# Transformer block with causal attention and routed plus shared experts

A Trainium2 kernel in raw Bass, and a series of changes to it. Each change is traced through the code, then its result is given.

The kernel normalises two batches of 512 tokens, projects them to queries, keys and values, runs causal attention in eight groups of four heads, and then applies a shared expert and routed experts over 128-token slots. Outside the attention loop, PE fills PSUM banks in the order that `prep_units` and `post_units` list, and ScalarE and VectorE empty them; `Banks` turns each unit name into a bank and into counts for the `filled` and `emptied` waits. Pool builds the constants, computes `rstd` with `pow`, masks the exponentials and moves tokens with indirect DMAs, while SP issues most of the loads and stores. Every order between engines is an explicit semaphore wait, and many operands are split into a high and a low part so that three matmuls keep the precision.

## The inputs

The reference program's inputs, by name, type and shape:

~~~text
L0_attn_x: float32 [2, 512, 256]
L0_attn_Wqkv: float32 [768, 256]
L0_attn_bqkv: float32 [768]
L0_attn_Wout: float32 [256, 256]
L0_attn_bout: float32 [256]
L0_ffn_router_w: float32 [8, 256]
L0_ffn_w_gate_up: float32 [8, 256, 1024]
L0_ffn_w_down: float32 [8, 512, 256]
L0_ffn_shared_gate_up: float32 [256, 1024]
L0_ffn_shared_down: float32 [512, 256]
~~~

## The kernel

This version passes the check below. Parts that the changes do not touch are left out, as marked.

~~~python
from contextlib import ExitStack
import concourse.bass as bass
from concourse import mybir
ALU = mybir.AluOpType
ACT = mybir.ActivationFunctionType
AX = mybir.AxisListType
F32 = mybir.dt.float32
F32R = mybir.dt.float32r
BF16 = mybir.dt.bfloat16
U32 = mybir.dt.uint32
PE_ENGINE = mybir.EngineType.PE
P = 128
NEG = -1e30
EPS = 1e-5
class Banks:
    def __init__(self, units):
        self.names = [n for n, _ in units]
        self.index = {n: i for i, n in enumerate(self.names)}
        self.who = dict(units)
    def bank(self, name):
        return self.index[name] % 8
    def filled(self, name):
        return self.index[name] + 1
    def emptied(self, name, engine):
        return sum(engine in self.who[n] for n in self.names[: self.index[name] + 1])
    def before(self, name):
        i = self.index[name] - 8
        return self.names[i] if i >= 0 else None
def build_block(nc, x, Wqkv, bqkv, Wout, bout, router_w, w_gate_up, w_down, shared_gate_up, shared_down, out):
    NB, S, D = x.shape
    H, HD = 16, 16
    NT = NB * S // P
    TB = S // P
    KC = D // P
    E, _, F2 = w_gate_up.shape
    F = F2 // 2
    FC = F // P
    SLOTS = NT + E - 1
    NG = 4
    SCALE = float(HD) ** -0.5
    assert (D, HD, S, TB, KC, E, F) == (256, 16, 512, 4, 2, 8, 512)
    ctx = ExitStack()
    with ctx:
        def sem(name):
            return ctx.enter_context(nc.semaphore(name))
        BASE = 16512
        KB = 1024
        def at(name, shape, dt, offset):
            return nc.alloc_sbuf_tensor_at(name, shape, dt, offset=BASE + offset)
# ... lines 50 to 91 left out
        def little(name, shape, dt, size):
            t = at(name, shape, dt, small[0])
            n = size
            for k in shape[1:]:
                n *= k
            small[0] += (n + 31) // 32 * 32
            return t
# ... lines 99 to 140 left out
        ps = ctx.enter_context(nc.psum_tensor("ps", [P, 8, 512], F32))
# ... lines 142 to 145 left out
        xs_dram = nc.dram_tensor("xs_dram", (SLOTS * P, D), F32).ap()
        y_dram = nc.dram_tensor("y_dram", (SLOTS * P, D), F32).ap()
        x_loaded = [sem(f"x_loaded{b}") for b in range(NB)]
        w_loaded = sem("w_loaded")
        bias_loaded = sem("bias_loaded")
        bo_loaded = sem("bo_loaded")
        wgu_loaded = sem("wgu_loaded")
# ... lines 153 to 156 left out
        dve_step = sem("dve_step")
        consts_ready = sem("consts_ready")
        rconsts_ready = sem("rconsts_ready")
        zero_ready = sem("zero_ready")
        var_ready = sem("var_ready")
        rstd_ready = sem("rstd_ready")
        norm_ready = sem("norm_ready")
        prep_filled = sem("prep_filled")
        prep_act = sem("prep_act")
        prep_dve = sem("prep_dve")
# ... lines 167 to 197 left out
        out_stored = sem("out_stored")
        prep_units = [(f"W{i}", "AD") for i in range(3)] + [("WO", "AD"), ("RW", "AD")]
        for b in range(NB):
            prep_units += [(f"X{b}{kc}", "AD") for kc in range(KC)]
            prep_units += [(f"QK{b}{mt}", "AD") for mt in range(4)]
            prep_units += [(f"V{b}{i}", "D") for i in range(2)]
            for p in range(8):
                prep_units += [(f"SQ{b}{p}", "D"), (f"SK{b}{p}", "A")]
        prep = Banks(prep_units)
        post_units = []
        for b in range(NB):
# ... lines 209 to 218 left out
        post_units += [("xt0", "A"), ("g0", "A"), ("u0", "D"), ("xt1", "A")]
        for s in range(SLOTS):
            if s + 1 < SLOTS:
                post_units += [(f"g{s + 1}", "A")]
            post_units += [(f"ht{s}", "D")]
            if s + 2 < SLOTS:
                post_units += [(f"xt{s + 2}", "A")]
            if s + 1 < SLOTS:
                post_units += [(f"u{s + 1}", "D")]
            post_units += [(f"dn{s}", "A")]
        post = Banks(post_units)
        GROUPS = NB * NG
        M_BANKS = 12
        def m_plan():
            return [([0], 3), ([1], 3), ([2], 3), ([3], 3), ([0], 2), ([1], 2), ([2], 2), ([3], 2),
                    ([0, 2], 1), ([1, 3], 1), ([0, 2], 0), ([1, 3], 0)]
        def st_plan(u):
            if u < 2:
                return [(2 * u + i, 0, i, 0) for i in range(2)]
            if u < 4:
                return [(2 * (u - 2) + i, kt, i, c) for i in range(2) for kt, c in ((3, 0), (1, P))]
            return [(2 * jj + par, 2, par, 256 * jj) for par in range(2) for jj in range(2)]
        def pt_place(j, kt):
            for u in range(5):
                for j2, kt2, i, c in st_plan(u):
                    if (j2, kt2) == (j, kt):
                        return u, 512 * i + c
        MT_ORDER = [2 * (j % 2) + j // 2 for j in range(4)]
        block = ctx.enter_context(nc.Block())
        def row_broadcast(ap, lo, n):
            return bass.AP(tensor=ap.tensor, offset=lo, ap=[[0, P], [1, n]])
        @block.sync
        def _(sp):
            for b in range(NB):
                sp.dma_start(x_sb[:, TB * b:TB * b + TB, :], x[b].rearrange("(t p) d -> p t d", p=P)) \
                    .then_inc(x_loaded[b], 16)
            sp.wait_ge(zero_ready, 1)
            sp.dma_start(xs_dram.rearrange("(s p) d -> p s d", p=P),
                         zero_sb[:, :].unsqueeze(1).to_broadcast([P, SLOTS, D])).then_inc(slots_zeroed, 16)
            sp.wait_ge(prep_filled, len(prep_units))
            sp.wait_ge(prep_dve, prep.emptied("SK17", "D"))
            sp.wait_ge(prep_act, prep.emptied("SK17", "A"))
            sp.wait_ge(slots_zeroed, 16)
            wgu_v = wgu_sb[:, :].rearrange("p (e k n) -> p e k n", e=E, k=KC)
            next_expert = 0
            def load_wgu(n):
                nonlocal next_expert
                for _ in range(n):
                    if next_expert < E:
                        sp.dma_start(wgu_v[:, next_expert, :, :],
                                     w_gate_up[next_expert].rearrange("(k p) n -> p k n", p=P)).then_inc(wgu_loaded, 16)
                        next_expert += 1
            for g in range(GROUPS):
                b, gi = divmod(g, NG)
                sp.wait_ge(mT_act, g + 1)
                sp.wait_ge(mT_dve, g + 1)
                for par in range(2):
                    for row, src in ((48, mT_hi), (49, mT_lo)):
                        r = 64 * par + row
                        dst = q_op[b][r:r + 1, 2 * gi:2 * gi + 2, :].bitcast(F32)
                        sp.dma_start(dst.rearrange("o j (t k) -> o (j t) k", k=P),
                                     src[8 * par:8 * par + 8, :].bitcast(F32)).then_inc(max_placed, 16)
                if g < 6:
                    load_wgu(2)
                if g == 5:
                    sp.wait_ge(st_filled, 5 * NG)
                    sp.dma_start(sgu_raw[:, :, :], shared_gate_up.rearrange("(k p) n -> p k n", p=P)).then_inc(shared_loaded, 16)
                    sp.dma_start(sdn_raw[:, :, :], shared_down.rearrange("(k p) n -> p k n", p=P)).then_inc(shared_loaded, 16)
                    sp.dma_start(bo_bc[:, :], row_broadcast(bout, 0, D)).then_inc(bo_loaded, 16)
            sp.wait_ge(st_filled, 5 * GROUPS)
            wdn_v = wdn_sb[:, :].rearrange("p (e k n) -> p e k n", e=E, k=FC)
            for e in range(E):
                sp.dma_start(wdn_v[:, e, :, :], w_down[e].rearrange("(k p) n -> p k n", p=P)).then_inc(wdn_loaded, 16)
            sp.wait_ge(scattered, 16 * NT)
            def load_slots(s):
                if s >= 3:
                    sp.wait_ge(post_filled, post.filled(f"xt{s - 3}"))
                sp.dma_start(xin[:, s % 3, :], xs_dram[s * P:s * P + P, :]).then_inc(xin_loaded[s % 3], 16)
            for s in range(3):
                load_slots(s)
            for s in range(SLOTS):
                sp.wait_ge(post_act, post.emptied(f"dn{s}", "A"))
                sp.dma_start(y_dram[s * P:s * P + P, :], ysl[:, s % 2, :]).then_inc(y_stored[s % 2], 16)
                if s + 3 < SLOTS:
                    load_slots(s + 3)
            for t in range(NT):
                b, i = divmod(t, TB)
                sp.wait_ge(final_ready, t + 1)
                sp.dma_start(out[b, i * P:i * P + P, :], x_sb[:, t, :]).then_inc(out_stored, 16)
            sp.wait_ge(out_stored, 16 * NT)
        @block.gpsimd
        def _(pool):
            steps = 0
            def step(ins):
                nonlocal steps
                steps += 1
                ins.then_inc(pool_step, 1)
            step(pool.memset(ident[:, :], 0.0))
            step(pool.memset(mhalf[:, :], -0.5))
            pool.memset(zero_sb[:, :], 0.0).then_inc(zero_ready, 1)
            pool.wait_ge(pool_step, steps)
            step(pool.affine_select(out=ident[:, :], in_=ident[:, :], compare_op=ALU.not_equal, fill=1.0,
                                    base=0, pattern=[[-1, P]], channel_multiplier=1))
            pool.wait_ge(pool_step, steps)
            pool.memset(k_ones[:, :], 0.0).then_inc(consts_ready, 1)
            def rstd_of(n, tiles):
                pool.wait_ge(var_ready, n + 1)
                pool.tensor_tensor(rstd[:, tiles], var_e[:, tiles], mhalf[:, tiles], ALU.pow).then_inc(rstd_ready, 1)
            rstd_of(0, slice(0, TB))
            step(pool.memset(sel[:, :, :, :].bitcast(F32), 0.0))
            step(pool.memset(mask2[:, :, :], 0.0))
            step(pool.memset(ident_b[:, :], 0.0))
            step(pool.memset(v_sb[:, :, :, 16:32], 1.0))
            pool.wait_ge(pool_step, steps)
            sel_v = sel[:, :, :, :].rearrange("p m h (r x) -> p m (h r) x", r=2)
            for m, part in ((0, 0), (0, 2), (1, 1), (2, 0), (2, 1), (3, 2)):
                view = sel_v[:, m, :, 16 * part:16 * part + 16]
                step(pool.affine_select(out=view, in_=view.bitcast(F32), compare_op=ALU.not_equal, fill=1.0,
                                        base=0, pattern=[[-16, 8], [-1, 16]], channel_multiplier=1))
            step(pool.affine_select(out=ident_b[:, :], in_=ident_b[:, :], compare_op=ALU.not_equal, fill=1.0,
                                    base=0, pattern=[[-1, P]], channel_multiplier=1))
            step(pool.affine_select(out=mask2[:, :, :], in_=mask2[:, :, :], compare_op=ALU.is_ge, fill=NEG,
                                    base=0, pattern=[[0, 2], [-1, P]], channel_multiplier=1))
            for r, op in ((48, ALU.not_equal), (49, ALU.not_equal), (112, ALU.not_equal), (113, ALU.not_equal)):
                pool.wait_ge(pool_step, steps)
                step(pool.affine_select(out=k_ones[:, :], in_=k_ones[:, :], compare_op=op, fill=1.0,
                                        base=-r, pattern=[[0, 1]], channel_multiplier=1))
            pool.wait_ge(pool_step, steps)
            pool.memset(rmax[:, :, :], 0.0).then_inc(consts_ready, 1)
            rstd_of(1, slice(TB, 2 * TB))
            def causal(g, u):
                pool.wait_ge(exp_done, 5 * g + u + 1)
                if u < 2:
                    view = pT[:, u, :].rearrange("p (i c) -> p i c", i=2)[:, :, 0:P]
                    pattern = [[0, 2], [1, P]]
                elif u < 4:
                    view = pT[:, u, :].rearrange("p (i c) -> p i c", i=2)[:, :, 0:2 * P]
                    pattern = [[0, 2], [0, 2], [1, P]]
                else:
                    view = pT[:, u, :].rearrange("p (i c) -> p i c", i=4)[:, :, 0:P]
                    pattern = [[0, 4], [1, P]]
                pool.affine_select(out=view, in_=view, compare_op=ALU.is_ge, fill=0.0, base=0,
                                   pattern=pattern, channel_multiplier=-1).then_inc(causal_done, 1)
            def shared_lo(n):
                for c in n:
                    pool.wait_ge(sh_hi, c + 1)
                    if c < 4:
                        k, half = divmod(c, 2)
                        o, r, h = (w[:, k, 512 * half:512 * half + 512] for w in (sgu_lo, sgu_raw, sgu_hi))
                    else:
                        o, r, h = (w[:, 2 * (c - 4):2 * (c - 4) + 2, :] for w in (sdn_lo, sdn_raw, sdn_hi))
                    pool.tensor_tensor(o, r, h.bitcast(F32), ALU.subtract).then_inc(sh_lo, 1)
# ... lines 371 to 388 left out
            for n in range(2, 2 + 2 * NB):
                b = (n - 2) % NB
                rstd_of(n, slice(TB * b, TB * b + TB))
            pool.wait_ge(slots_zeroed, 16)
            pool.wait_ge(pos_ready, 1)
            for t in range(NT):
                pool.wait_ge(gated_ready, t + 1)
                pool.indirect_dma_start(xs_dram, bass.IndirectOffsetOnAxis(pos_u[:, t:t + 1], 0),
                                        tok_sb[:, t, :], None).then_inc(scattered, 16)
            pool.wait_ge(y_stored[0], 16 * ((SLOTS + 1) // 2))
            pool.wait_ge(y_stored[1], 16 * (SLOTS // 2))
            for t in range(NT):
                pool.indirect_dma_start(yg_sb[:, t, :], None, y_dram,
                                        bass.IndirectOffsetOnAxis(pos_u[:, t:t + 1], 0)).then_inc(y_gathered[t], 16)
            for n in range(2 + 2 * NB, 2 + 2 * NB + NT // 2):
                t = 2 * (n - 2 - 2 * NB)
                rstd_of(n, slice(t, t + 2))
        @block.scalar
        def _(act):
            act.dma_start(wqkv_raw[:, :, :], Wqkv.rearrange("(r p) d -> p r d", p=P)).then_inc(w_loaded, 16)
            act.dma_start(wout_raw[:, :, :], Wout.rearrange("(r p) d -> p r d", p=P)).then_inc(w_loaded, 16)
            act.dma_start(rw_sb[0:E, :], router_w).then_inc(w_loaded, 16)
            act.dma_start(bqk_raw[0:4, :], bqkv[0:2 * D].rearrange("(m p) -> m p", p=P)).then_inc(w_loaded, 16)
            act.dma_start(bv_bc[:, :], row_broadcast(bqkv, 2 * D, D)).then_inc(bias_loaded, 16)
            def prep_unit(name, out_ap, in_ap, **kw):
                act.wait_ge(prep_filled, prep.filled(name))
                act.activation(out_ap, in_ap, ACT.Identity if kw else ACT.Copy, **kw).then_inc(prep_act, 1)
            wT_f = wT_hi[:, :, :].rearrange("p k n -> p (k n)")
            for i in range(3):
                prep_unit(f"W{i}", wT_f[:, 512 * i:512 * i + 512], ps[:, prep.bank(f"W{i}"), :])
            prep_unit("WO", woT_hi[:, :, :].rearrange("p k n -> p (k n)"), ps[:, prep.bank("WO"), :])
            act.wait_ge(prep_filled, prep.filled("RW"))
            act.activation(bqk[:, :], ps[:, prep.bank("RW"), KC * E:KC * E + 4], ACT.Copy).then_inc(bias_loaded, 1)
            prep_unit("RW", rwT_hi[:, :, :].rearrange("p k n -> p (k n)"), ps[:, prep.bank("RW"), 0:KC * E])
            act.wait_ge(bias_loaded, 17)
            for b in range(NB):
                for kc in range(KC):
                    prep_unit(f"X{b}{kc}", tT_hi[:, kc, S * b:S * b + S], ps[:, prep.bank(f"X{b}{kc}"), :])
                for mt in range(4):
                    prep_unit(f"QK{b}{mt}", qk_hi[:, mt, :], ps[:, prep.bank(f"QK{b}{mt}"), :], bias=bqk[:, mt:mt + 1])
                act.wait_ge(consts_ready, 2)
                for p in range(8):
                    prep_unit(f"SK{b}{p}", k_op[b][:, p, :], ps[:, prep.bank(f"SK{b}{p}"), :], bias=k_ones[:, 0:1])
            def exps(g, u):
                n = 5 * g + u
                act.wait_ge(st_filled, n + 1)
                if g >= 1:
                    act.wait_ge(pv_done, 3 * (g - 1) + (1, 1, 2, 2, 3)[u])
                act.activation(pT[:, u, :], st_ps[n % 2].rearrange("p i c -> p (i c)"), ACT.Exp, scale=SCALE) \
                    .then_inc(exp_done, 1)
            def oT_copy(g):
                act.wait_ge(pv_done, 3 * g + 3)
                if g >= 2:
                    act.wait_ge(o_filled, g - 1)
                act.activation(oT_sb[:, g % 2, :], o_ps, ACT.Copy).then_inc(oT_copied, 1)
            def max_hi(g):
                act.wait_ge(mT_filled, g + 1)
                if g >= 1:
                    act.wait_ge(max_placed, 64 * g)
                act.activation(mT_hi[:, :], t_ps[0:16, 0:P], ACT.Copy, scale=-1.0).then_inc(mT_act, 1)
            def shared_hi(cs):
                for c in cs:
                    act.wait_ge(shared_loaded, 32)
                    if c < 4:
                        k, half = divmod(c, 2)
                        o, r = (w[:, k, 512 * half:512 * half + 512] for w in (sgu_hi, sgu_raw))
                    else:
                        o, r = (w[:, 2 * (c - 4):2 * (c - 4) + 2, :] for w in (sdn_hi, sdn_raw))
                    act.activation(o, r, ACT.Copy).then_inc(sh_hi, 1)
            for s in range(GROUPS + 3):
                if 0 <= s - 2 < GROUPS:
# ... lines 460 to 471 left out
                if s == 9:
                    shared_hi([4, 5])
            def post_unit(name, out_ap, in_ap, func=ACT.Copy):
                act.wait_ge(post_filled, post.filled(name))
                return act.activation(out_ap, in_ap, func).then_inc(post_act, 1)
            for b in range(NB):
                for kc in range(KC):
                    post_unit(f"A{b}{kc}", tT_hi[:, kc, S * b:S * b + S], ps[:, post.bank(f"A{b}{kc}"), :])
            def shared_hidden(b, ft):
                post_unit(f"G{b}{ft}", silu_sb[:, ft % 2, :], ps[:, post.bank(f"G{b}{ft}"), :], ACT.Silu)
            def shared_hidden_hi(b, ft):
                act.wait_ge(post_dve, post.emptied(f"U{b}{ft}", "D"))
                if b == 1:
                    act.wait_ge(post_filled, post.filled("DN01"))
                act.activation(hT_hi[:, ft, :], h_sb[:, ft % 2, :], ACT.Copy).then_inc(hT_hi_ready, 1)
            for b in range(NB):
                for kc in range(KC):
# ... lines 489 to 500 left out
                for i in range(2):
                    name = f"DN{b}{i}"
                    post_unit(name, ysh_sb[:, TB * b + 2 * i:TB * b + 2 * i + 2, :].rearrange("p t d -> p (t d)"),
                              ps[:, post.bank(name), :])
            def slot_xT(s):
                if s >= 2:
                    act.wait_ge(post_filled, post.filled(f"u{s - 2}"))
                post_unit(f"xt{s}", xinT[:, s % 2, :, :].rearrange("p k t -> p (k t)"),
                          ps[:, post.bank(f"xt{s}"), 0:KC * P])
            def slot_silu(s):
                if s >= 2:
                    act.wait_ge(post_dve, post.emptied(f"u{s - 2}", "D"))
                else:
                    act.wait_ge(post_dve, post.emptied(f"U1{FC - 2 + s}", "D"))
                post_unit(f"g{s}", silu_sb[:, s % 2, :], ps[:, post.bank(f"g{s}"), :], ACT.Silu)
            slot_xT(0)
            slot_silu(0)
            slot_xT(1)
            for s in range(SLOTS):
                if s + 1 < SLOTS:
                    slot_silu(s + 1)
                if s + 2 < SLOTS:
                    slot_xT(s + 2)
                if s >= 2:
# ... lines 525 to 527 left out
        def _(dve):
            steps = 0
            def step(ins):
                nonlocal steps
                steps += 1
                return ins.then_inc(dve_step, 1)
            def settle():
                dve.wait_ge(dve_step, steps)
            norms = 0
            def norm_stats(src, tiles):
                nonlocal norms
                for t in tiles:
                    step(dve.bn_stats(stats[:, t, :], src[:, t, :]))
                settle()
                for t in tiles:
                    step(dve.bn_aggr(mv[:, t, :], stats[:, t, :]))
                settle()
                lo, hi = tiles[0], tiles[-1] + 1
                dve.tensor_scalar(var_e[:, lo:hi], mv[:, lo:hi, 1], EPS, None, ALU.add).then_inc(var_ready, 1)
                norms += 1
            def norm_apply(dst, src, t):
                return dve.tensor_scalar(dst[:, t, :], src[:, t, :], mv[:, t, 0:1], rstd[:, t:t + 1],
                                         ALU.subtract, ALU.mult)
            def batch_tiles(b):
                return list(range(TB * b, TB * b + TB))
            def prep_lo(name, out_ap, hi_ap, n=512):
                dve.wait_ge(prep_act, prep.emptied(name, "A"))
                dve.tensor_tensor(out_ap, ps[:, prep.bank(name), 0:n], hi_ap, ALU.subtract).then_inc(prep_dve, 1)
            def first_norm(b):
                dve.wait_ge(x_loaded[b], 16)
                norm_stats(x_sb, batch_tiles(b))
                dve.wait_ge(rstd_ready, norms)
                for t in batch_tiles(b):
                    norm_apply(tok_sb, x_sb, t).then_inc(norm_ready, 1)
# ... lines 562 to 568 left out
            prep_lo("RW", rwT_lo[:, :, :].rearrange("p k n -> p (k n)"),
                    rwT_hi[:, :, :].rearrange("p k n -> p (k n)").bitcast(F32), KC * E)
            dve.wait_ge(bias_loaded, 17)
            for b in range(NB):
                for kc in range(KC):
# ... lines 574 to 576 left out
                for mt in range(4):
                    name = f"QK{b}{mt}"
                    dve.wait_ge(prep_act, prep.emptied(name, "A"))
                    dve.scalar_tensor_tensor(out=qk_lo[:, mt, :], in0=ps[:, prep.bank(name), :], scalar=bqk[:, mt:mt + 1],
                                             in1=qk_hi[:, mt, :].bitcast(F32), op0=ALU.add, op1=ALU.subtract) \
                        .then_inc(prep_dve, 1)
                for i in range(2):
                    name = f"V{b}{i}"
                    dve.wait_ge(prep_filled, prep.filled(name))
                    for n in range(2):
                        t = TB * b + 2 * i + n
# ... lines 588 to 591 left out
                for p in range(8):
                    name = f"SQ{b}{p}"
                    dve.wait_ge(prep_filled, prep.filled(name))
                    dve.tensor_copy(q_op[b][:, p, :], ps[:, prep.bank(name), :]).then_inc(prep_dve, 1)
            dve.wait_ge(consts_ready, 2)
            def maxima(g, banks):
                for i in banks:
                    heads, qt = m_plan()[i]
                    n = M_BANKS * g + i
                    w = P * (qt + 1)
                    dve.wait_ge(m_filled, n + 1)
                    if g >= 2:
                        dve.wait_ge(mT_filled, g - 1)
                    c = 4 * MT_ORDER[heads[0]] + qt
                    dve.tensor_reduce(rmax[:, g % 2, c:c + 4 * (len(heads) - 1) + 1:4],
                                      m_ps[n % 2][:, 0:w * len(heads)].rearrange("p (h c) -> p h c", c=w),
                                      AX.X, ALU.max).then_inc(m_reduced, 1)
            def max_lo(g):
                dve.wait_ge(mT_act, g + 1)
                dve.scalar_tensor_tensor(out=mT_lo[:, :], in0=t_ps[0:16, 0:P], scalar=-1.0,
                                         in1=mT_hi[:, :].bitcast(F32), op0=ALU.mult, op1=ALU.subtract) \
                    .then_inc(mT_dve, 1)
            def normalise(g):
                b, gi = divmod(g, NG)
                dve.wait_ge(o_filled, g + 1)
                blocks = t_ps.rearrange("p (q j c) -> p q j c", q=TB, j=4)
                settle()
                step(dve.reciprocal(orec[:, :].rearrange("p (q j) -> p q j", j=4), blocks[:, :, :, HD]))
                settle()
                dst = tok_sb[:, TB * b:TB * b + TB, 64 * gi:64 * gi + 64].rearrange("p q (j d) -> p q j d", d=HD)
                dve.tensor_tensor(dst, blocks[:, :, :, 0:HD],
                                  orec[:, :].rearrange("p (q j) -> p q j", j=4).unsqueeze(3).to_broadcast([P, TB, 4, HD]),
                                  ALU.mult).then_inc(o_normed, 1)
# ... lines 625 to 634 left out
            for b in range(NB):
# ... lines 636 to 640 left out
                for i in range(2):
                    name = f"OP{b}{i}"
                    t = TB * b + 2 * i
                    dve.wait_ge(post_filled, post.filled(name))
                    dve.tensor_tensor(tok_sb[:, t:t + 2, :], ps[:, post.bank(name), :].rearrange("p (t d) -> p t d", t=2),
                                      bo_bc[:, :].unsqueeze(1).to_broadcast([P, 2, D]), ALU.add).then_inc(post_dve, 1)
# ... lines 647 to 660 left out
            def shared_hidden(b, ft):
                name = f"U{b}{ft}"
                dve.wait_ge(post_filled, post.filled(name))
                dve.wait_ge(post_act, post.emptied(f"G{b}{ft}", "A"))
                if ft >= 2 or b:
                    dve.wait_ge(hT_hi_ready, FC * b + ft - 1)
                    dve.wait_ge(hT_lo_ready, FC * b + ft - 1)
                dve.tensor_tensor(h_sb[:, ft % 2, :], ps[:, post.bank(name), :], silu_sb[:, ft % 2, :], ALU.mult) \
                    .then_inc(post_dve, 1)
            def shared_hidden_lo(b, ft):
                dve.wait_ge(hT_hi_ready, FC * b + ft + 1)
                dve.tensor_tensor(hT_lo[:, ft, :], h_sb[:, ft % 2, :], hT_hi[:, ft, :].bitcast(F32), ALU.subtract) \
                    .then_inc(hT_lo_ready, 1)
# ... lines 674 to 688 left out
            def slots():
                dve.wait_ge(post_filled, post.filled("RK"))
                bank = ps[:, post.bank("RK"), :]
                ranks = bank[:, 0:NT * E].rearrange("p (t e) -> p t e", e=E)
# ... lines 693 to 720 left out
            for b in range(NB):
# ... lines 722 to 726 left out
                name = f"R{b}"
                dve.wait_ge(post_filled, post.filled(name))
                dve.tensor_copy(logits[:, TB * b:TB * b + TB, :].rearrange("p t e -> p (t e)"),
                                ps[:, post.bank(name), 0:TB * E]).then_inc(post_dve, 1)
                if b == 1:
                    routing()
# ... lines 733 to 738 left out
            def slot_mul(s):
                name = f"u{s}"
                dve.wait_ge(post_filled, post.filled(name))
                dve.wait_ge(post_act, post.emptied(f"g{s}", "A"))
                if s >= 2:
                    dve.wait_ge(post_filled, post.filled(f"ht{s - 2}"))
                else:
                    dve.wait_ge(hT_lo_ready, NB * FC)
                dve.tensor_tensor(h_sb[:, s % 2, :], ps[:, post.bank(name), :], silu_sb[:, s % 2, :], ALU.mult) \
                    .then_inc(post_dve, 1)
            slot_mul(0)
            for s in range(SLOTS):
                name = f"ht{s}"
                dve.wait_ge(post_filled, post.filled(name))
                if s >= 2:
                    dve.wait_ge(post_filled, post.filled(f"dn{s - 2}"))
                dve.tensor_copy(rhT[:, s % 2, :, :].rearrange("p k t -> p (k t)"), ps[:, post.bank(name), :]) \
                    .then_inc(post_dve, 1)
                if s + 1 < SLOTS:
                    slot_mul(s + 1)
            dve.wait_ge(post_act, post.emptied("DN11", "A"))
# ... lines 760 to 773 left out
        def _(pe):
            def mm(o, lhsT, rhs, start, stop):
                return pe.matmul(o, lhsT, rhs, start=start, stop=stop)
            def split_mm(o, pairs, start=True, stop=True):
                n, total = 0, 3 * len(pairs)
                for (a_hi, a_lo), (b_hi, b_lo) in pairs:
                    for a, c in ((a_hi, b_hi), (a_hi, b_lo), (a_lo, b_hi)):
                        last = mm(o, a, c, start and n == 0, stop and n == total - 1)
                        n += 1
                return last
            def enter_prep(name):
                prev = prep.before(name)
                if prev:
                    for engine, s in (("A", prep_act), ("D", prep_dve)):
                        if engine in prep.who[prev]:
                            pe.wait_ge(s, prep.emptied(prev, engine))
                return ps[:, prep.bank(name), :]
            pe.wait_ge(consts_ready, 1)
            pe.wait_ge(w_loaded, 64)
            for w in range(3):
                bank = enter_prep(f"W{w}")
                for i in range(4):
                    kc, r = divmod(4 * w + i, 6)
                    last = pe.transpose(bank[:, P * i:P * i + P], wqkv_raw[:, r, kc * P:kc * P + P], ident[:, :])
                last.then_inc(prep_filled, 1)
            bank = enter_prep("WO")
            for i in range(4):
                kc, r = divmod(i, 2)
                last = pe.transpose(bank[:, P * i:P * i + P], wout_raw[:, r, kc * P:kc * P + P], ident[:, :])
            last.then_inc(prep_filled, 1)
            bank = enter_prep("RW")
            for kc in range(KC):
                last = pe.transpose(bank[:, E * kc:E * kc + E], rw_sb[0:E, kc * P:kc * P + P], ident[0:E, 0:E])
            last = pe.transpose(bank[:, KC * E:KC * E + 4], bqk_raw[0:4, :], ident[0:4, 0:4])
            last.then_inc(prep_filled, 1)
            def hl(hi, lo, *index):
                return hi[index], lo[index]
            every = slice(None)
            for b in range(NB):
                toks = slice(S * b, S * b + S)
                pe.wait_ge(norm_ready, TB * (b + 1))
                for kc in range(KC):
                    bank = enter_prep(f"X{b}{kc}")
                    for i in range(TB):
                        last = pe.transpose(bank[:, P * i:P * i + P], tok_sb[:, TB * b + i, kc * P:kc * P + P], ident[:, :])
                    last.then_inc(prep_filled, 1)
                for mt in range(4):
                    bank = enter_prep(f"QK{b}{mt}")
                    pe.wait_ge(prep_dve, prep.emptied(f"X{b}1", "D"))
                    split_mm(bank, [(hl(wT_hi, wT_lo, every, kc, slice(mt * P, mt * P + P)),
                                     hl(tT_hi, tT_lo, every, kc, toks)) for kc in range(KC)]).then_inc(prep_filled, 1)
                for i in range(2):
                    bank = enter_prep(f"V{b}{i}")
                    for n in range(2):
                        t = TB * b + 2 * i + n
                        last = split_mm(bank[:, D * n:D * n + D],
                                        [(hl(tT_hi, tT_lo, every, kc, slice(t * P, t * P + P)),
                                          hl(wT_hi, wT_lo, every, kc, slice(2 * D, 3 * D))) for kc in range(KC)])
                    last.then_inc(prep_filled, 1)
                pe.wait_ge(consts_ready, 2)
                for p in range(8):
                    for name, m, mt in ((f"SQ{b}{p}", 0, p // 4), (f"SK{b}{p}", 2, 2 + p // 4)):
                        bank = enter_prep(name)
                        pe.wait_ge(prep_dve, prep.emptied(f"QK{b}{mt}", "D"))
                        mm(bank, sel[:, m, p % 4, :], qk_hi[:, mt, :], True, False)
                        mm(bank, sel[:, m + 1, p % 4, :], qk_lo[:, mt, :], False, True).then_inc(prep_filled, 1)
            def head_rows(j):
                return slice(64 * (j % 2), 64 * (j % 2) + 64)
            def m_scores(g, banks):
                b, gi = divmod(g, NG)
# ... lines 844 to 857 left out
            def max_transpose(g):
                pe.wait_ge(m_reduced, M_BANKS * (g + 1))
                if g >= 3:
                    pe.wait_ge(o_normed, g - 2)
                pe.transpose(t_ps[0:16, 0:P], rmax[:, g % 2, :], ident[:, :]).then_inc(mT_filled, 1)
            def st_scores(g, u):
                b, gi = divmod(g, NG)
# ... lines 865 to 870 left out
                plan = st_plan(u)
                for k, (j, kt, i, c) in enumerate(plan):
                    rows, pair = head_rows(j), 2 * gi + j // 2
                    w = S - kt * P
                    closes = all(i2 != i for _, _, i2, _ in plan[k + 1:])
                    last = mm(st_ps[n % 2][:, i, c:c + w], k_op[b][rows, pair, kt * P:kt * P + P],
                              q_op[b][rows, pair, kt * P:S], i not in opened, closes)
                    opened.add(i)
                last.then_inc(st_filled, 1)
            def pv(g, kts, units):
                b, gi = divmod(g, NG)
                pe.wait_ge(causal_done, 5 * g + units)
                if kts[0] == 0 and g >= 1:
                    pe.wait_ge(oT_copied, g)
                for kt in kts:
                    for j in range(4):
                        u, c = pt_place(j, kt)
                        w = S - kt * P
                        last = pe.matmul(o_ps[32 * j:32 * j + 32, kt * P:S], v_sb[:, TB * b + kt, 4 * gi + j, :],
                                         pT[:, u, c:c + w], start=kt == 0, stop=kt == 2,
                                         tile_position=(0, 32 * j))
                last.then_inc(pv_done, 1)
            def o_transposes(g):
                pe.wait_ge(oT_copied, g + 1)
                pe.wait_ge(mT_dve, min(g + 3, GROUPS))
                if g >= 1:
                    pe.wait_ge(o_normed, g)
                for qt in range(TB):
                    last = pe.transpose(t_ps[:, P * qt:P * qt + P], oT_sb[:, g % 2, P * qt:P * qt + P], ident[:, :])
                last.then_inc(o_filled, 1)
            pe.wait_ge(prep_dve, prep.emptied("SK17", "D"))
            pe.wait_ge(prep_act, prep.emptied("SK17", "A"))
            for s in range(GROUPS + 3):
                e, m = s - 2, s
# ... lines 905 to 931 left out
            def enter_post(name):
                prev = post.before(name)
                if prev:
                    for engine, s in (("A", post_act), ("D", post_dve)):
                        if engine in post.who[prev]:
                            pe.wait_ge(s, post.emptied(prev, engine))
                return ps[:, post.bank(name), :]
            pe.wait_ge(o_normed, GROUPS)
            pe.wait_ge(exp_done, 5 * GROUPS)
# ... lines 941 to 955 left out
            for b in range(NB):
                toks = slice(S * b, S * b + S)
                pe.wait_ge(norm_ready, TB * NB + TB * (b + 1))
                for kc in range(KC):
                    bank = enter_post(f"X{b}{kc}")
# ... lines 961 to 999 left out
            def owner(s):
                return nc.values_load(own_u[0:1, s:s + 1], engines=(PE_ENGINE,), min_val=0, max_val=E - 1,
                                      skip_runtime_bounds_check_because="own_u is clamped to 0..E-1 when it is written")
            def slot_xT(s):
                bank = enter_post(f"xt{s}")
                pe.wait_ge(xin_loaded[s % 3], 16 * (s // 3 + 1))
                for kc in range(KC):
                    last = pe.transpose(bank[:, P * kc:P * kc + P], xin[:, s % 3, kc * P:kc * P + P], ident[:, :])
                last.then_inc(post_filled, 1)
            def slot_half(s, e, half):
                name = f"{'gu'[half]}{s}"
                bank = enter_post(name)
                pe.wait_ge(post_act, post.emptied(f"xt{s}", "A"))
                for kc in range(KC):
                    last = mm(bank, xinT[:, s % 2, kc, :],
                              wgu_sb[:, bass.ds(e * (KC * F2) + (kc * F2 + half * F), F)], kc == 0, kc == KC - 1)
                last.then_inc(post_filled, 1)
            def slot_hT(s):
                bank = enter_post(f"ht{s}")
                pe.wait_ge(post_dve, post.emptied(f"u{s}", "D"))
                for k in range(FC):
                    last = pe.transpose(bank[:, P * k:P * k + P], h_sb[:, s % 2, P * k:P * k + P], ident[:, :])
                last.then_inc(post_filled, 1)
            def slot_down(s, e):
                bank = enter_post(f"dn{s}")
                pe.wait_ge(post_dve, post.emptied(f"ht{s}", "D"))
                for k in range(FC):
                    last = mm(bank[:, 0:D], rhT[:, s % 2, k, :],
                              wdn_sb[:, bass.ds(e * (FC * D) + k * D, D)], k == 0, k == FC - 1)
                last.then_inc(post_filled, 1)
# ... lines 1030 to 1046 left out
INPUTS = ["L0_attn_x", "L0_attn_Wqkv", "L0_attn_bqkv", "L0_attn_Wout", "L0_attn_bout", "L0_ffn_router_w",
          "L0_ffn_w_gate_up", "L0_ffn_w_down", "L0_ffn_shared_gate_up", "L0_ffn_shared_down"]
def kernel(**inputs):
# ... lines 1050 to 1054 left out
    for name in INPUTS:
        a = np.ascontiguousarray(inputs[name])
        arrays[name] = a
        args.append(nc.dram_tensor(name, a.shape, mybir.dt.from_np(a.dtype), kind="ExternalInput").ap())
    out = nc.dram_tensor("out", inputs["L0_attn_x"].shape, F32, kind="ExternalOutput").ap()
# ... lines 1060 to 1063 left out
~~~

## The check

Each version is built for the chip and then run in the instruction-level simulator with its race detector on. The run must end, and the outputs must be finite and agree with the reference within bounds. A version can fail by a data race (a PSUM bank conflict among them), a semaphore race, a deadlock, NaN or inf, wrong values, a read of memory that it has not written, or a refusal by the build. The simulator fills memory that was never written with NaN and refuses most reads of bytes that still belong to an earlier tile.

## Change 1, to the kernel above

This one passes the check and is taken as given; a later change starts from it.

~~~diff
--- before.py
+++ after.py
@@ -329,6 +329,7 @@
             step(pool.memset(mask2[:, :, :], 0.0))
             step(pool.memset(ident_b[:, :], 0.0))
             step(pool.memset(v_sb[:, :, :, 16:32], 1.0))
+            rstd_of(1, slice(TB, 2 * TB))
             pool.wait_ge(pool_step, steps)
             sel_v = sel[:, :, :, :].rearrange("p m h (r x) -> p m (h r) x", r=2)
             for m, part in ((0, 0), (0, 2), (1, 1), (2, 0), (2, 1), (3, 2)):
@@ -345,7 +346,6 @@
                                         base=-r, pattern=[[0, 1]], channel_multiplier=1))
             pool.wait_ge(pool_step, steps)
             pool.memset(rmax[:, :, :], 0.0).then_inc(consts_ready, 1)
-            rstd_of(1, slice(TB, 2 * TB))
             def causal(g, u):
                 pool.wait_ge(exp_done, 5 * g + u + 1)
                 if u < 2:
@@ -426,7 +426,6 @@
                     prep_unit(f"X{b}{kc}", tT_hi[:, kc, S * b:S * b + S], ps[:, prep.bank(f"X{b}{kc}"), :])
                 for mt in range(4):
                     prep_unit(f"QK{b}{mt}", qk_hi[:, mt, :], ps[:, prep.bank(f"QK{b}{mt}"), :], bias=bqk[:, mt:mt + 1])
-                act.wait_ge(consts_ready, 2)
                 for p in range(8):
                     prep_unit(f"SK{b}{p}", k_op[b][:, p, :], ps[:, prep.bank(f"SK{b}{p}"), :], bias=k_ones[:, 0:1])
             def exps(g, u):
~~~

## Change 2, to the kernel above

~~~diff
--- before.py
+++ after.py
@@ -417,10 +417,9 @@
             for i in range(3):
                 prep_unit(f"W{i}", wT_f[:, 512 * i:512 * i + 512], ps[:, prep.bank(f"W{i}"), :])
             prep_unit("WO", woT_hi[:, :, :].rearrange("p k n -> p (k n)"), ps[:, prep.bank("WO"), :])
-            act.wait_ge(prep_filled, prep.filled("RW"))
-            act.activation(bqk[:, :], ps[:, prep.bank("RW"), KC * E:KC * E + 4], ACT.Copy).then_inc(bias_loaded, 1)
             prep_unit("RW", rwT_hi[:, :, :].rearrange("p k n -> p (k n)"), ps[:, prep.bank("RW"), 0:KC * E])
-            act.wait_ge(bias_loaded, 17)
+            act.wait_ge(bias_loaded, 32)
+            act.wait_ge(consts_ready, 2)
             for b in range(NB):
                 for kc in range(KC):
                     prep_unit(f"X{b}{kc}", tT_hi[:, kc, S * b:S * b + S], ps[:, prep.bank(f"X{b}{kc}"), :])
@@ -789,7 +788,7 @@
                             pe.wait_ge(s, prep.emptied(prev, engine))
                 return ps[:, prep.bank(name), :]
             pe.wait_ge(consts_ready, 1)
-            pe.wait_ge(w_loaded, 64)
+            pe.wait_ge(w_loaded, 48)
             for w in range(3):
                 bank = enter_prep(f"W{w}")
                 for i in range(4):
@@ -804,7 +803,6 @@
             bank = enter_prep("RW")
             for kc in range(KC):
                 last = pe.transpose(bank[:, E * kc:E * kc + E], rw_sb[0:E, kc * P:kc * P + P], ident[0:E, 0:E])
-            last = pe.transpose(bank[:, KC * E:KC * E + 4], bqk_raw[0:4, :], ident[0:4, 0:4])
             last.then_inc(prep_filled, 1)
             def hl(hi, lo, *index):
                 return hi[index], lo[index]
~~~

The PE transpose of `bqk_raw` and the ScalarE copy into `bqk` are removed, ScalarE waits for `bias_loaded` at 32 and `consts_ready` at 2, and PE waits for `w_loaded` at 48. Two things are to be checked: whether `w_loaded` at 48 means `wqkv_raw`, `wout_raw` and `rw_sb` have landed, and whether the remaining code writes `bqk` and raises `bias_loaded` to every awaited count.

Four ScalarE-queue loads add 16 each to `w_loaded`: `wqkv_raw`, `wout_raw`, `rw_sb[0:E, :]` and `bqk_raw[0:4, :]`. The last is still issued, so the total is 64 and `pe.wait_ge(w_loaded, 48)` asks for any 48 of it. The Trainium skill's DMA page says that completion is not FIFO per issuing engine, and that a load on k engines has the other 16 − k counts written at once; the four rows of `bqk_raw` use four engines, so 12 counts come early. The last three loads alone also make 48. PE may pass while `wqkv_raw` is still landing, and its first transposes read `wqkv_raw`. The wait names no definite set of loads: a semaphore race, real on the chip too.

The deleted copy wrote `bqk`, which the `QK` units take as bias, and gave `bias_loaded` its seventeenth count; the `bv_bc` load gives 16. ScalarE now awaits 32 and VectorE 17. That second fault comes later: ScalarE reaches its wait only after unit `RW`, which PE fills after passing the `w_loaded` wait.

Verdict: it fails with a semaphore race.

Result: the version failed with a semaphore race.

~~~text
SemaphoreRace: PE (I-1791) waits for semaphore $102 w_loaded >= 48, which can be met by Activation (I-527) (incremented it to 16), Activation (I-528) (incremented it to 32), Activation (I-529) (incremented it to 48) and also by Activation (I-528) (incremented it to 32), Activation (I-529) (incremented it to 48), Activation (I-530) (incremented it to 64): on hardware the wait may pass after either.
~~~

## Change 3, on top of change 1

~~~diff
--- before.py
+++ after.py
@@ -236,7 +236,7 @@
             if u < 2:
                 return [(2 * u + i, 0, i, 0) for i in range(2)]
             if u < 4:
-                return [(2 * (u - 2) + i, kt, i, c) for i in range(2) for kt, c in ((3, 0), (1, P))]
+                return [(2 * (u - 2) + i, kt, i, c) for i in range(2) for kt, c in ((1, 0), (3, 384))]
             return [(2 * jj + par, 2, par, 256 * jj) for par in range(2) for jj in range(2)]
         def pt_place(j, kt):
             for u in range(5):
@@ -329,7 +329,6 @@
             step(pool.memset(mask2[:, :, :], 0.0))
             step(pool.memset(ident_b[:, :], 0.0))
             step(pool.memset(v_sb[:, :, :, 16:32], 1.0))
-            rstd_of(1, slice(TB, 2 * TB))
             pool.wait_ge(pool_step, steps)
             sel_v = sel[:, :, :, :].rearrange("p m h (r x) -> p m (h r) x", r=2)
             for m, part in ((0, 0), (0, 2), (1, 1), (2, 0), (2, 1), (3, 2)):
~~~

In `st_plan`, units 2 and 3 now place key tile 1 at column 0 and key tile 3 at column 384, and Pool's early call `rstd_of(1, ...)` is deleted. Two things are to be checked: whether the view in `causal` covers exactly the diagonal blocks at their new columns, and whether `rstd_ready` still reaches the count that VectorE's second `first_norm` awaits.

`pt_place` reads `st_plan`, so `pv` follows the new columns. Key tile 1 is 384 wide and fills columns 0 to 383; key tile 3 is 128 wide and fills 384 to 511. For these units `causal` still takes `[:, :, 0:2 * P]` and masks two triangles, at 0 to 127 and 128 to 255. The first is key tile 1's diagonal. The second is key tile 1 against query tile 2, which needs no mask, and the diagonal at 384 stays unmasked. That gives wrong values, if attention is reached.

`rstd_of(0, ...)` brings `rstd_ready` to 1. VectorE's second `first_norm` raises `var_ready` to 2 and `norms` to 2, then waits for `rstd_ready` at 2. With `n` = 1 deleted, Pool's next printed call is `n` = 2, which waits for `var_ready` at 3. Only a third `norm_stats` gives that, behind VectorE's own wait. The circle is closed.

`norm_ready` stays at 4, PE can get no further than its wait for 8 before `X10`, and SP never sees `prep_filled` at 53. PE's attention loop waits for `SK17`, so the mask fault is never met.

Verdict: it deadlocks.

Result: the version deadlocked.

~~~text
DeadlockException: Deadlock detected!
simulate(): machine quiescent with 45 timeline(s) still parked — deadlock:
  core 0 I-1017: parked on SemWait { wait: SyncWait { sync_type: semaphore, id: 115, ant_name: Some("rstd_ready"), wait_mode: sem_ge_imm, wait_value: Some(2), wait_reg: None }, receive_overhead_ns: 7 }
  core 0 I-1018: parked on DeviceAcquire { device: Engine { engine: DVE, component: WAIT_STAGE }, role: OTHER, parts: DeviceParts { mask: 65535, mode: 0 } }
  core 0 I-1019: parked on DeviceAcquire { device: Engine { engine: DVE, component: WAIT_STAGE }, role: OTHER, parts: DeviceParts { mask: 65535, mode: 0 } }
  core 0 I-1020: parked on DeviceAcquire { device: Engine { engine: DVE, component: WAIT_STAGE }, role: OTHER, parts: DeviceParts { mask: 65535, mode: 0 } }
[cut]
~~~

## Change 4, to the kernel above

~~~diff
--- before.py
+++ after.py
@@ -278,12 +278,13 @@
                         dst = q_op[b][r:r + 1, 2 * gi:2 * gi + 2, :].bitcast(F32)
                         sp.dma_start(dst.rearrange("o j (t k) -> o (j t) k", k=P),
                                      src[8 * par:8 * par + 8, :].bitcast(F32)).then_inc(max_placed, 16)
-                if g < 6:
+                if g < 3:
                     load_wgu(2)
                 if g == 5:
                     sp.wait_ge(st_filled, 5 * NG)
                     sp.dma_start(sgu_raw[:, :, :], shared_gate_up.rearrange("(k p) n -> p k n", p=P)).then_inc(shared_loaded, 16)
                     sp.dma_start(sdn_raw[:, :, :], shared_down.rearrange("(k p) n -> p k n", p=P)).then_inc(shared_loaded, 16)
+                    load_wgu(2)
                     sp.dma_start(bo_bc[:, :], row_broadcast(bout, 0, D)).then_inc(bo_loaded, 16)
             sp.wait_ge(st_filled, 5 * GROUPS)
             wdn_v = wdn_sb[:, :].rearrange("p (e k n) -> p e k n", e=E, k=FC)
~~~

The SP queue issues expert loads through `load_wgu(2)` for `g < 3`, and issues one more pair at `g == 5` after the `sgu_raw` and `sdn_raw` loads. Two things are to be checked: whether all `E` experts are still loaded before PE reads `wgu_sb`, and whether the `wgu_sb` bytes of the last two experts are free of other use when their loads now run.

`load_wgu(n)` issues loads while `next_expert < E`, with `E` = 8, each adding 16 to `wgu_loaded`. Under `g < 6` all eight went out at `g` = 0 to 3. Now `g` = 0, 1, 2 issue experts 0 to 5, and `g == 5` issues 6 and 7: still 8 × 16 = 128. The pair stands behind `sp.wait_ge(st_filled, 5 * NG)`, a count of 20 from score matmuls on `k_op` and `q_op`, which use no expert weight. PE reads `wgu_sb` in `slot_half`, after unit `xt{s}`, whose input SP loads only after this loop. So all loads are issued ahead of that input, no circle arises, and `wgu_loaded` reaches the same total for its unchanged waits.

Before the loop SP waits for `prep_filled` at 53, `SK17` emptied and `slots_zeroed` at 16; these still precede every expert load. In the kernel above, experts 6 and 7 had to lie untouched from `g` = 3 until `slot_half`. A load at `g` = 5 falls inside that span, and `wgu_v[:, next_expert, :, :]` keeps the slices disjoint. The bytes are free.

Verdict: it passes the check.

Result: the version passed the check.
